# A change to a kernel

A Trainium2 kernel in Tile for eight cores. Each change is traced through the code before it is run; then its result is given, and at the end why.

## The inputs

From the reference program:

~~~python
kernel_name = 'mk_flamingo_gated_d1_seqx_r2_3cc987'
~~~

The reference program's inputs, by name, type and shape, before any split over the cores:

~~~text
x: bfloat16 [8, 512, 1024]
ctx_2048: bfloat16 [8, 512, 1024]
g_xattn: bfloat16 [1]
g_ffn: bfloat16 [1]
L0_xattn_time_decay: bfloat16 [1024]
L0_xattn_time_first: bfloat16 [1024]
L0_ffn_w1: bfloat16 [4096, 1024]
L0_ffn_b1: bfloat16 [4096]
L0_ffn_w2: bfloat16 [1024, 4096]
L0_ffn_b2: bfloat16 [1024]
~~~

## The kernel

This version passes the check below.

~~~python
import math
from contextlib import ExitStack
from concourse import bass, mybir
from concourse.libnrt import PhysicalAddress, get_dma_mask_from_physical, logical_to_physical_core_id
from concourse.masks import make_identity
F = mybir.dt.float32
FR = mybir.dt.float32r
B = mybir.dt.bfloat16
H = mybir.dt.float16
ACT = mybir.ActivationFunctionType
OP = mybir.AluOpType
AX = mybir.AxisListType.X
ENG = mybir.EngineType
EIGHT = ("core_a", "core_b", "hbm")
GROUPS = [list(range(8))]
MAGIC = 1536.0
QMAX = 127.0
C28 = 28.0 * math.log(2.0)
NEG = -1.0e30
def input_shard_spec():
    return {
        "x": (EIGHT, None, None),
        "ctx_2048": (EIGHT, None, None),
        "L0_ffn_w1": (EIGHT, None),
        "L0_ffn_w2": (EIGHT, None),
    }
def kernel(tc, ins, outs):
    nc = tc.nc
    with nc.allow_low_precision(reason="float32r, fp16 and bf16 intermediates"):
        with tc.manual_schedule(engines={ENG.PE, ENG.DVE, ENG.Activation}):
            _body(tc, nc, ins, outs[0])
def _body(tc, nc, ins, out):
    v, s, g, pe, sy = nc.vector, nc.scalar, nc.gpsimd, nc.tensor, nc.sync
    x_in, c_in = ins["x"][0], ins["ctx_2048"][0]
    w1_in, w2_in = ins["L0_ffn_w1"], ins["L0_ffn_w2"]
    with ExitStack() as st:
        P = st.enter_context(tc.sbuf_pool(name="persist", bufs=1))
        PB = st.enter_context(tc.sbuf_pool(name="pb", bufs=2))
        PS = st.enter_context(tc.psum_pool(name="ps", bufs=2))
        def bank(shape, dt, name, tag):
            return PS.tile(shape, dt, name=name, tag=tag)
        st1 = ExitStack()
        S1 = st1.enter_context(tc.sbuf_pool(name="s1", bufs=1, side="right"))
        R1 = st1.enter_context(tc.sbuf_pool(name="r1", bufs=2, side="right"))
        x = S1.tile([128, 4, 1024], B, name="x")
        ctx = S1.tile([128, 4, 1024], B, name="ctx")
        w1x = P.tile([128, 6, 1024], B, name="w1", tag="W1_3")
        w1 = w1x[:, 0:4]
        nD = w1x[:, 4:6].rearrange("p a (b f) -> p (a b) f", f=512)
        w2 = P.tile([128, 4096], B, name="w2")
        pack = P.tile([48, 128], B, name="pack")
        gb = P.tile([128, 2], B, name="gb")
        b2b = P.tile([128, 1024], B, name="b2b")
        for a in (0, 2, 1, 3):
            sy.dma_start(out=x[:, a, :], in_=x_in[a * 128 : (a + 1) * 128, :])
        sy.dma_start(out=gb[:, 0:1], in_=ins["g_xattn"][:].partition_broadcast(128))
        sy.dma_start(out=gb[:, 1:2], in_=ins["g_ffn"][:].partition_broadcast(128))
        sy.dma_start(out=pack[0:32, :], in_=ins["L0_ffn_b1"].rearrange("(a p) -> a p", p=128))
        sy.dma_start(out=pack[32:40, :], in_=ins["L0_xattn_time_decay"].rearrange("(a p) -> a p", p=128))
        sy.dma_start(out=pack[40:48, :], in_=ins["L0_xattn_time_first"].rearrange("(a p) -> a p", p=128))
        sy.dma_start(out=w1[:, 0, :], in_=w1_in[0:128, :])
        sy.dma_start(out=ctx[:], in_=c_in.rearrange("(a p) c -> p a c", p=128))
        sy.dma_start(out=w1[:, 1:4, :], in_=w1_in[128:512, :].rearrange("(a p) c -> p a c", p=128))
        own = (sy.partition_id() // 4) * 2048
        sy.dma_start(out=w2[:, 0:2048], in_=w2_in[:, bass.ds(own, 2048)])
        sy.dma_start(out=w2[:, 2048:4096], in_=w2_in[:, bass.ds(2048 - own, 2048)])
        sy.dma_start(out=b2b[:], in_=ins["L0_ffn_b2"][:].partition_broadcast(128))
        idf = P.tile([128, 128], F, name="idf")
        make_identity(nc, idf[:])
        onf = P.tile([128, 128], F, name="onf")
        g.memset(onf[:], 1.0)
        cst = P.tile([128, 4], F, name="cst")
        g.memset(cst[:, 0:1], MAGIC)
        g.memset(cst[:, 1:2], -0.5)
        g.memset(cst[:, 2:3], -MAGIC)
        g.memset(cst[:, 3:4], 2 * MAGIC)
        idb = P.tile([128, 128], B, name="idb")
        idh = P.tile([128, 128], H, name="idh")
        idn = P.tile([128, 128], H, name="idn")
        idr = P.tile([128, 128], FR, name="idr")
        onr = S1.tile([128, 128], FR, name="onr")
        mnr = S1.tile([128, 128], FR, name="mnr")
        mnb = S1.tile([128, 128], B, name="mnb")
        wrm = S1.tile([128, 512], B, name="wrm")
        v.tensor_copy(idb[:], idf[:])
        v.tensor_copy(idr[:], idf[:])
        v.tensor_copy(idh[:], idf[:])
        v.tensor_scalar(idn[:], idf[:], -1.0, None, OP.mult)
        v.tensor_copy(onr[:], onf[:])
        v.tensor_scalar(mnr[:], onf[:], 1.0 / 1024, None, OP.mult)
        v.tensor_scalar(mnb[:], onf[:], 1.0 / 1024, None, OP.mult)
        v.memset(wrm[:], 0.0)
        dif = S1.tile([128, 129], B, name="dif")
        g.memset(dif[:], 0.0)
        g.affine_select(out=dif[:], in_=dif[:], compare_op=OP.not_equal, fill=1.0, base=0,
                        pattern=[[-1, 129]], channel_multiplier=1)
        g.affine_select(out=dif[:], in_=dif[:], compare_op=OP.not_equal, fill=-1.0, base=1,
                        pattern=[[-1, 129]], channel_multiplier=1)
        S = S1.tile([128, 8, 513], F, name="S")
        g.memset(S[:, :, 0:1], NEG)
        gg = S1.tile([128, 4, 513], F, name="gg")
        g.memset(gg[:, :, 0:1], 0.0)
        def warm(n, tag, after=False, src=wrm):
            if after:
                v.memset(wrm[:, 0:2], 0.0)
            wp = bank([128, 512], F, "wp", tag)
            for i in range(n):
                pe.matmul(wp[:], idb[:], src[:, 0:512], start=True, stop=True, skip_group_check=True)
        th = P.tile([128, 2], F, name="th")
        ngr = S1.tile([128, 128], FR, name="ngr")
        gih = S1.tile([128, 128], H, name="gih")
        s.preload_act_table_set("sigmoid_and_others")
        prm = P.tile([128, 48], F, name="prm")
        b1c, uc = prm[:, 0:32], prm[:, 40:48]
        wc = P.tile([128, 8], F, name="wc")
        ew = P.tile([128, 8], F, name="ew")
        stats = S1.tile([128, 4, 2, 6], F, name="stats")
        mv = S1.tile([128, 4, 2], F, name="mv")
        rs = S1.tile([128, 4], F, name="rs")
        nm = S1.tile([128, 4], F, name="nm")
        xn = S1.tile([128, 4, 1024], FR, name="xn")
        ve = S1.tile([128, 4], F, name="ve")
        def bn(a):
            for j in range(2):
                v.bn_stats(stats[:, a, j, :], x[:, a, j * 512 : (j + 1) * 512])
            v.bn_aggr(mv[:, a, :], stats[:, a].rearrange("p j c -> p (j c)"))
            v.tensor_scalar(ve[:, a : a + 1], mv[:, a, 1:2], 0.0, 1e-5, OP.max, OP.add)
        def rstd(a, n):
            s.activation(rs[:, a : a + n], ve[:, a : a + n], ACT.Ln)
            s.activation(rs[:, a : a + n], rs[:, a : a + n], ACT.Exp, scale=-0.5)
        def nmean(eng, a, n=1):
            eng.scalar_tensor_tensor(nm[:, a : a + n], mv[:, a : a + n, 0], -1.0, rs[:, a : a + n], OP.mult, OP.mult)
        s.activation(xn[:, 2], x[:, 2], ACT.Identity, accum_out=stats[:, 2, 0, 0:1])
        s.activation(xn[:, 2], x[:, 2], ACT.Square, accum_out=stats[:, 2, 0, 1:2])
        bn(0)
        g.tensor_tensor(rs[:, 0:1], ve[:, 0:1], cst[:, 1:2], OP.pow)
        g.tensor_scalar(nm[:, 0:1], mv[:, 0, 0:1], rs[:, 0:1], -1.0, OP.mult, OP.mult)
        g.tensor_scalar(xn[:, 0], x[:, 0], rs[:, 0:1], nm[:, 0:1], OP.mult, OP.add)
        s.activation(th[:], gb[:], ACT.Tanh)
        s.preload_act_table_set("natural_log_exp_and_others")
        bn(1)
        rstd(1, 1)
        v.tensor_scalar(mv[:, 2, 0:1], stats[:, 2, 0, 0:1], 1.0 / 1024, None, OP.mult)
        v.bn_stats(stats[:, 3, 0, :], x[:, 3, 0:512])
        v.tensor_tensor(stats[:, 2, 0, 2:3], mv[:, 2, 0:1], mv[:, 2, 0:1], OP.mult)
        v.bn_stats(stats[:, 3, 1, :], x[:, 3, 512:1024])
        v.scalar_tensor_tensor(mv[:, 2, 1:2], stats[:, 2, 0, 1:2], 1.0 / 1024, stats[:, 2, 0, 2:3], OP.mult, OP.subtract)
        v.bn_aggr(mv[:, 3, :], stats[:, 3].rearrange("p j c -> p (j c)"))
        g.tensor_scalar(nm[:, 1:2], mv[:, 1, 0:1], rs[:, 1:2], -1.0, OP.mult, OP.mult)
        g.tensor_scalar(xn[:, 1], x[:, 1], rs[:, 1:2], nm[:, 1:2], OP.mult, OP.add)
        v.tensor_scalar(ve[:, 2:4], mv[:, 2:4, 1], 0.0, 1e-5, OP.max, OP.add)
        rstd(2, 2)
        pk = bank([128, 48], B, "pk", "st")
        pe.transpose(pk[:], pack[:], idb[0:48, 0:48])
        v.tensor_copy(prm[:], pk[:])
        nmean(v, 2)
        s.activation(xn[:, 2, 0:640], x[:, 2, 0:640], ACT.Identity, bias=nm[:, 2:3], scale=rs[:, 2:3])
        v.tensor_scalar(xn[:, 3], x[:, 3], mv[:, 3, 0:1], rs[:, 3:4], OP.subtract, OP.mult)
        v.tensor_scalar(xn[:, 2, 640:1024], x[:, 2, 640:1024], mv[:, 2, 0:1], rs[:, 2:3], OP.subtract, OP.mult)
        s.activation(wc[:], prm[:, 32:40], ACT.Exp)
        s.activation(ew[:], wc[:], ACT.Exp, scale=-1.0)
        sw = P.tile([128, 4, 2], F, name="sw")
        W1 = [P.tile([128, 8, 8, 128], B, name=f"W1_{a}") for a in range(2)]
        W1 += [P.tile([128, 8, 8, 128], B, name="W1_2"), None]
        sw1a = P.tile([128, 4, 8, 1], F, name="sw1a")
        wq = {}
        def w1_scale(a):
            v.tensor_reduce(sw[:, a, 0:1], w1[:, a, :], AX, OP.max, apply_absolute_value=True)
            v.tensor_scalar(sw[:, a, 0:1], sw[:, a, 0:1], 1.0 / QMAX, 1e-8, OP.mult, OP.max)
            v.reciprocal(sw[:, a, 1:2], sw[:, a, 0:1])
            wq[a] = q = PB.tile([128, 1024], H, name="q")
            g.tensor_scalar(q[:], w1[:, a], sw[:, a, 1:2], MAGIC, OP.mult, OP.add)
        def q_clamp(a):
            v.tensor_scalar(wq[a][:], wq[a][:], MAGIC - QMAX, MAGIC + QMAX, OP.max, OP.min)
        def w1_tr(a, tags):
            q = wq[a]
            ps = [bank([128, 4, 128], F, "tp", tag) for tag in tags]
            for h in range(2):
                single = h == a % 2
                for k in range(4):
                    halves = (h,) if single else (0, 1)
                    for x in halves:
                        pe.matmul(ps[h][:, k], q[:, x * 512 + k * 128 : x * 512 + k * 128 + 128],
                                  idh[:] if single and h == 0 else idn[:],
                                  start=(k == 0 and x == halves[0]), stop=(k == 3 and x == halves[-1]),
                                  skip_group_check=True)
            wq[a] = ps
        def w1_evac(a, act, wt, h):
            cols, offs = ((2, 3), (-MAGIC, 2 * MAGIC)) if a % 2 == 0 else ((3, 0), (2 * MAGIC, MAGIC))
            dst, src = wt[:, 4 * h : 4 * h + 4], wq[a][h][:]
            if act:
                s.activation(dst, src, ACT.Identity, bias=cst[:, cols[h] : cols[h] + 1])
            else:
                v.tensor_scalar(dst, src, offs[h], None, OP.add)
        def q_tr(a, tag):
            tp = bank([128, 8, 128], H, "tp", tag)
            for k in range(8):
                pe.transpose(tp[:, k], wq[a][:, k * 128 : (k + 1) * 128], idh[:])
            wq[a] = tp
        def gather(*parts):
            outs = [dst for dst, src in parts]
            with tc.collective(replica_groups=GROUPS, shared_outs=outs, sems=1) as cc:
                i = 0
                for dst, src in parts:
                    i += cc.remote_dma_broadcast_einops(dst, src, remote_sem=cc.sems[0], repeat="R p f -> S p R f")
                cc.wait_inc(cc.sems[0], i, acquire=outs)
        class Gather:
            def __init__(self, *outs):
                self.outs, self.inc = list(outs), 0
                self.block = tc.collective(replica_groups=GROUPS, shared_outs=self.outs, sems=1)
                self.cc = self.block.__enter__()
            def send(self, dst, src):
                self.inc += self.cc.remote_dma_broadcast_einops(dst, src, remote_sem=self.cc.sems[0],
                                                                repeat="R p f -> S p R f")
            def done(self):
                self.cc.wait_inc(self.cc.sems[0], self.inc, acquire=self.outs)
                self.block.__exit__(None, None, None)
        def q_evac(a, act=False):
            wt = PB.tile([128, 8, 128], B, name="wt")
            if act:
                s.activation(wt[:], wq.pop(a)[:], ACT.Identity, bias=cst[:, 2:3])
            else:
                v.tensor_scalar(wt[:], wq.pop(a)[:], MAGIC, None, OP.subtract)
            return wt
        def W1flat(a):
            return W1[a][:].rearrange("p r k f -> p r (k f)")
        def w1_parts(a, wt):
            return (sw1a[:, a], sw[:, a, 0:1]), (W1flat(a), wt[:].rearrange("p k f -> p (k f)"))
        def emit_k(ps, c, more):
            for a in range(4):
                pe.matmul(ps[:, a * 128 : (a + 1) * 128], xn[:, a, c * 128 : (c + 1) * 128], idr[:],
                          start=(a == 0), stop=(a == 3 and not more), skip_group_check=True)
        nkm = S1.tile([128, 8], F, name="nkm")
        nbs = S1.tile([128, 8], F, name="nbs")
        bg = S1.tile([128, 8], F, name="bg")
        eks, kps = {}, {}
        def kmat(c):
            kps[c] = kp = bank([128, 512], F, "kp", ("k", "k", "st")[c % 3])
            emit_k(kp, c, False)
        def kview(c):
            return xn[:, :, c * 128 : (c + 1) * 128]
        def km(c):
            kp = kps.pop(c)
            v.tensor_reduce(nkm[:, c : c + 1], kp[:], AX, OP.max, negate=True)
            ek = R1.tile([128, 512], F, name="ek", bufs=4)
            s.activation(ek[:], kp[:], ACT.Exp, bias=nkm[:, c : c + 1])
            s.copy(kview(c).bitcast(F), kp[:].rearrange("p (a f) -> p a f", a=4))
            eks[c] = ek
        def sscan(c):
            v.tensor_tensor_scan(S[:, c, 1:513], ew[:, c : c + 1].to_broadcast([128, 512]), eks.pop(c)[:], 0.0,
                                 OP.mult, OP.add)
        def ln(c):
            s.activation(S[:, c, 1:513], S[:, c, 1:513], ACT.Ln, scale=float(2.0**28))
        sss, dvs, xps, dps, pps, sqs, stat, es = {}, {}, {}, {}, {}, {}, {}, {}
        x1 = P.tile([128, 8, 512], FR, name="x1")
        def dpm(c):
            g.tensor_tensor(kview(c).bitcast(F), kview(c).bitcast(F),
                            S[:, c, 0:512].rearrange("p (a f) -> p a f", a=4), OP.subtract)
        def gates(c):
            dp = kview(c).bitcast(F)
            gc = gg[:, c % 4, 1:513].rearrange("p (a f) -> p a f", a=4)
            s.activation(gc, dp, ACT.Sigmoid, bias=bg[:, c : c + 1], scale=-1.0)
            sss[c] = R1.tile([128, 512], F, name="ss", bufs=4)
            s.activation(sss[c][:].rearrange("p (a f) -> p a f", a=4), dp, ACT.Sigmoid, bias=nbs[:, c : c + 1], scale=-1.0)
        def dvm(c):
            dvs[c] = dv = bank([128, 512], F, "dv", "dv")
            for a in range(4):
                n = 129 if a < 3 else 128
                pe.matmul(dv[:, a * 128 : a * 128 + n], ctx[:, a, c * 128 : (c + 1) * 128], dif[:, 0:n],
                          start=(a == 0), stop=(a == 3), skip_group_check=True)
        def xpm(c):
            xps[c] = xp = bank([128, 512], F, "xp", ("xp", "xp", "k", "k")[c % 4])
            n = 0
            for a in range(4):
                for lhs, rhs in ((x, idb), (ctx, gih)):
                    pe.matmul(xp[:, a * 128 : (a + 1) * 128], lhs[:, a, c * 128 : (c + 1) * 128], rhs[:],
                              start=(n == 0), stop=False, skip_group_check=True)
                    n += 1
        def escan(c):
            es[c] = e = R1.tile([128, 512], F, name="e", bufs=3)
            v.tensor_tensor_scan(e[:], gg[:, c % 4, 0:512], dvs.pop(c)[:], 0.0, OP.mult, OP.add)
        def ppm(c):
            pps[c] = pp = R1.tile([128, 512], FR, name="pp")
            eng = g if c in POOL_PP else v
            eng.tensor_tensor(pp[:], es.pop(c)[:], sss.pop(c)[:], OP.mult)
        def xfm(c):
            pe.matmul(xps[c][:], ngr[:], pps.pop(c)[:], start=False, stop=True, skip_group_check=True)
        def x1c(c):
            xp = xps.pop(c)
            sqs[c] = sq = R1.tile([128, 512], B, name="sq", bufs=4)
            s.copy(x1[:, c], xp[:])
            if c in (4, 5, 7):
                s.activation(sq[:], xp[:], ACT.Square)
            elif c == 6:
                v.tensor_tensor(sq[:], x1[:, c].bitcast(F), x1[:, c].bitcast(F), OP.mult)
            else:
                g.tensor_tensor(sq[:], x1[:, c].bitcast(F), x1[:, c].bitcast(F), OP.mult)
        def stats2(c):
            if c == 0:
                stat[0] = bank([128, 512], F, "sm", "st")
                stat[1] = bank([128, 512], F, "sq_ps", "st")
            pe.matmul(stat[0][:], mnr[:], x1[:, c], start=(c == 0), stop=(c == 7), skip_group_check=True)
            pe.matmul(stat[1][:], mnb[:], sqs.pop(c)[:], start=(c == 0), stop=(c == 7), skip_group_check=True)
        POOL_PP = (2, 5)
        v.tensor_scalar(gih[:], idf[:], th[:, 0:1], None, OP.mult)
        v.tensor_scalar(ngr[:], idf[:], th[:, 0:1], -1.0, OP.mult, OP.mult)
        kmat(0)
        kmat(1)
        kmat(2)
        for c in range(8):
            km(c)
            if c + 3 < 8:
                kmat(c + 3)
            if c >= 1:
                sscan(c - 1)
                ln(c - 1)
                dpm(c - 1)
            if c == 2:
                xpm(0)
                dvm(0)
            if c == 3:
                xpm(1)
                dvm(1)
            if c == 6:
                warm(3, "st", True)
        warm(3, "st", True)
        sscan(7)
        ln(7)
        v.scalar_tensor_tensor(nbs[:], uc, C28, nkm[:], OP.add, OP.add)
        v.scalar_tensor_tensor(bg[:], wc[:], C28, nkm[:], OP.add, OP.add)
        v.tensor_scalar(nbs[:], nbs[:], -1.0, None, OP.mult)
        v.tensor_scalar(bg[:], bg[:], -1.0, None, OP.mult)
        warm(8, "st", True)
        w1_scale(0)
        s.preload_act_table_set("sigmoid_and_others")
        dpm(7)
        for i in range(9):
            if i < 8:
                gates(i)
            if 3 <= i < 8:
                x1c(i - 3)
            if i < 8:
                escan(i)
            if 1 <= i < 7:
                dvm(i + 1)
                xpm(i + 1)
            if i in (4, 5):
                stats2(i - 4)
            if i == 7:
                w1_tr(0, ("dv", "dv"))
            if 1 <= i < 9:
                ppm(i - 1)
                xfm(i - 1)
            if i == 1:
                q_clamp(0)
            if i >= 6:
                stats2(i - 4)
        ZT = ("xp", "xp", "dv", "dv", "k", "st", "k", "st")
        zs = {}
        def z_a(c):
            zs[c] = zp = bank([128, 512], F, "zp", ZT[c])
            pe.matmul(zp[:], idr[:], x1[:, c], start=True, stop=False, skip_group_check=True)
        x1c(5)
        wt0 = PB.tile([128, 8, 128], B, name="wt")
        w1_evac(0, False, wt0, 0)
        x1c(6)
        x1c(7)
        w1_evac(0, False, wt0, 1)
        gather(*w1_parts(0, wt0))
        w1_scale(1)
        for c in (5, 6, 7):
            stats2(c)
        z_a(0)
        z_a(1)
        z_a(2)
        z_a(4)
        rst = S1.tile([128, 512], F, name="rst")
        m2 = R1.tile([128, 512], F, name="m2", tag="e", bufs=3)
        nmr = S1.tile([1, 512], FR, name="nmr")
        s.activation(m2[:], stat[0][:], ACT.Square)
        s.preload_act_table_set("natural_log_exp_and_others")
        v.tensor_tensor(rst[:], stat[1][:], m2[:], OP.subtract)
        v.tensor_scalar(rst[:], rst[:], 0.0, 1e-5, OP.max, OP.add)
        v.tensor_scalar(nmr[:], stat[0][0:1, :], -1.0, None, OP.mult)
        q_clamp(1)
        am = S1.tile([128, 8], F, name="am")
        xh = S1.tile([128, 8, 512], F, name="xh", tag="S")
        azs = {}
        def absz(c):
            if c == 3 or c >= 5:
                z_a(c)
            pe.matmul(zs[c][:], onr[0:1, :], nmr[:], start=False, stop=True, skip_group_check=True)
            azs[c] = az = R1.tile([128, 512], F, name="az", tag="ek", bufs=4)
            s.activation(az[:], zs[c][:], ACT.Abs)
        s.activation(rst[:], rst[:], ACT.Ln)
        s.activation(rst[:], rst[:], ACT.Exp, scale=-0.5)
        absz(0)
        absz(1)
        for c in range(8):
            if c >= 2:
                absz(c)
            az = azs.pop(c)
            v.tensor_tensor_reduce(az[:], az[:], rst[:], 1.0, 0.0, OP.mult, OP.max, am[:, c : c + 1])
        z0 = R1.tile([128, 512], F, name="z0", tag="e", bufs=3)
        s.copy(z0[:], zs[4][:])
        zc = {4: z0}
        for c in (7, 6, 5):
            zc[c] = R1.tile([128, 512], F, name="zc", tag="ss", bufs=4)
            s.copy(zc[c][:], zs[c][:])
            g.tensor_tensor(xh[:, c], zc[c][:], rst[:], OP.mult)
        g.tensor_tensor(xh[:, 4], zc[4][:], rst[:], OP.mult)
        def scale_send(cols, name, tag):
            loc = P.tile([128, 1], F, name=name + "l")
            v.tensor_reduce(loc[:], cols, AX, OP.max)
            bp = bank([128, 128], F, "bp", tag)
            pe.matmul(bp[:], loc[:].to_broadcast([128, 128]), idf[:], start=True, stop=True)
            v.tensor_reduce(loc[:], bp[:], AX, OP.max)
            al = P.tile([128, 8, 1], F, name=name + "a")
            gather((al[:], loc[:]))
            return al
        def scale_recv(al, name):
            sc = P.tile([128, 2], F, name=name + "s")
            v.tensor_reduce(sc[:, 0:1], al[:].rearrange("p r f -> p (r f)"), AX, OP.max)
            v.tensor_scalar(sc[:, 0:1], sc[:, 0:1], 1.0 / QMAX, 1e-8, OP.mult, OP.max)
            v.reciprocal(sc[:, 1:2], sc[:, 0:1])
            return sc
        def xhm(c):
            v.tensor_tensor(xh[:, c], zc.get(c, zs[c])[:], rst[:], OP.mult)
        s.preload_act_table_set("gelu_and_others")
        al = scale_send(am[:], "gx", "k")
        w1_tr(1, ("st", "st"))
        warm(6, "k")
        for c in (3, 2):
            zc[c] = R1.tile([128, 512], F, name="zc", tag="ek", bufs=4)
            s.copy(zc[c][:], zs[c][:])
            g.tensor_tensor(xh[:, c], zc[c][:], rst[:], OP.mult)
        xhm(0)
        wt1 = PB.tile([128, 8, 128], B, name="wt")
        w1_evac(1, False, wt1, 0)
        w1_evac(1, True, wt1, 1)
        gather(*w1_parts(1, wt1))
        warm(4, "k")
        sx = scale_recv(al, "gx")
        xq = P.tile([128, 8, 512], B, name="xq")
        ssc = P.tile([128, 2, 4, 8], F, name="ssc")
        def xq_a(eng, c, n):
            t = R1.tile([128, 2, 512], H, name="xq16", tag="ss", bufs=4)[:, 0:n]
            if eng is s:
                s.activation(t, xh[:, c : c + n], ACT.Identity, bias=cst[:, 0:1], scale=sx[:, 1:2])
            else:
                eng.tensor_scalar(t, xh[:, c : c + n], sx[:, 1:2], MAGIC, OP.mult, OP.add)
            return t, c, n
        def xq_b(t, c, n):
            v.tensor_scalar(t, t, MAGIC - QMAX, MAGIC + QMAX, OP.max, OP.min)
        def xq_c(t, c, n):
            v.tensor_scalar(xq[:, c : c + n], t, MAGIC, None, OP.subtract)
        def xq_d(k, t):
            v.tensor_tensor(nD[:, k], xq[:, k + 4], xq[:, k], OP.subtract)
        a7 = xq_a(v, 7, 1)
        a6 = xq_a(s, 6, 1)
        xq_b(*a7)
        xq_c(*a7)
        a4 = xq_a(s, 4, 1)
        xq_b(*a6)
        xq_c(*a6)
        a5 = xq_a(s, 5, 1)
        xhm(1)
        xq_b(*a4)
        xq_c(*a4)
        a0 = xq_a(v, 0, 1)
        a1 = xq_a(s, 1, 1)
        xq_b(*a5)
        xq_c(*a5)
        a3 = xq_a(s, 3, 1)
        a2 = xq_a(s, 2, 1)
        for t in (a0, a1, a3, a2):
            xq_b(*t)
            xq_c(*t)
            xq_d(t[1], t)
        st1.close()
        S2 = st.enter_context(tc.sbuf_pool(name="s2", bufs=1, side="right"))
        R2 = st.enter_context(tc.sbuf_pool(name="r2", bufs=2, side="right"))
        HT = [S2.tile([128, 8, 512], F, name="h0")]
        hm = P.tile([128, 33], F, name="hm")
        HT.append(W1[0][:].rearrange("p r k f -> p r (k f)").bitcast(F))
        TAGS = ("k", "dv", "xp", "st")
        sw2 = P.tile([128, 6], F, name="sw2")
        frow = S2.tile([128, 8, 128], F, name="frow")
        WD = S2.tile([128, 2, 8, 8, 128], B, name="WD", tag="WD")
        WX = S2.tile([128, 2, 8, 8, 128], B, name="WX")
        xb = [S2.tile([128, 1024], B, name=f"xb{a}") for a in range(3)]
        def w2_part(a):
            v.tensor_reduce(sw2[:, a : a + 1], w2[:, a * 1024 : (a + 1) * 1024], AX, OP.max, apply_absolute_value=True)
        def w2_scale():
            v.tensor_reduce(sw2[:, 4:5], sw2[:, 0:4], AX, OP.max)
            v.tensor_scalar(sw2[:, 4:5], sw2[:, 4:5], 1.0 / QMAX, 1e-8, OP.mult, OP.max)
            v.reciprocal(sw2[:, 5:6], sw2[:, 4:5])
        rows = {}
        def w2_dg():
            rows[0] = dg = P.tile([128, 128], F, name="dg", tag="dg")
            v.tensor_scalar(dg[:], idf[:], sw2[:, 4:5], None, OP.mult)
        def w2_row(tag):
            rows[1] = bp = bank([128, 128], F, "bp", tag)
            pe.matmul(bp[:], onf[:], rows[0][:], start=True, stop=True)
        def w2_row2():
            row = P.tile([128, 128], F, name="row", tag="dg")
            v.tensor_copy(row[:], rows[1][:])
            rows[2] = row
        def w2_q(a):
            wq[4 + a] = q = PB.tile([128, 1024], H, name="q")
            s.activation(q[:], w2[:, a * 1024 : (a + 1) * 1024], ACT.Identity, bias=cst[:, 0:1], scale=sw2[:, 5:6])
        def w2_diff(c):
            v.tensor_tensor(wq[6 + c][:], wq[6 + c][:], wq[4 + c][:], OP.subtract)
        def w2_send(a):
            if a < 2:
                wt, dst = q_evac(4 + a, a == 0), WD[:, a]
            else:
                wt, dst = PB.tile([128, 8, 128], B, name="wt"), WX[:, a - 2]
                s.copy(wt[:], wq.pop(4 + a)[:])
            return dst.rearrange("p r k f -> p r (k f)"), wt[:].rearrange("p k f -> p (k f)")
        def b2s():
            v.tensor_scalar(b2b[:], b2b[:], th[:, 1:2], None, OP.mult)
        xt = {}
        def xbt(n, tag):
            a, j = n // 2, n % 2
            if len(xb) == a:
                xb.append(PB.tile([128, 1024], B, name=f"xb{a}", tag="q"))
            xt[n] = tp = bank([128, 4, 128], FR, "tpx", tag)
            for c in range(4):
                pe.transpose(tp[:, c], x1[:, j * 4 + c, a * 128 : (a + 1) * 128], idr[:])
        def xbc(n, dve=False):
            a, j = n // 2, n % 2
            dst, src = xb[a][:, j * 512 : (j + 1) * 512], xt.pop(n)[:].bitcast(F).rearrange("p c f -> p (c f)")
            if dve:
                v.tensor_copy(dst, src)
            else:
                s.copy(dst, src)
        nY1, Y6x, Y7x = (R2.tile([128, 4, 256], B, name="yx", tag="h16", bufs=3) for n in range(3))
        WS = WD[:, 1].rearrange("p r k f -> p (r k f)")
        nDc = WS[:, 0:2048].rearrange("p (k f) -> p k f", k=4)
        XS = [[WS[:, 2048 + (4 * b + n) * 512 : 2560 + (4 * b + n) * 512].rearrange("p (k f) -> p k f", k=4)
               for n in range(4)] for b in range(2)]
        pairs = [((0, n), (1, n)) for n in range(4, 8)] + [((1, n), (1, n + 2)) for n in range(2)]
        pairs += [((2, n), (3, n)) for n in range(8)]
        LAST = len(pairs) - 1
        def Bx(k, q):
            return xq[:, 4 * k : 4 * k + 4, q * 256 : (q + 1) * 256]
        def scales(a):
            v.tensor_scalar(ssc[:, 0, a], sw1a[:, a, :, 0], sx[:, 0:1], None, OP.mult)
            v.tensor_scalar(ssc[:, 1, a], sw1a[:, a, :, 0], sx[:, 0:1], -1.0, OP.mult, OP.mult)
        def Ax(a, r, h):
            return W1[a][:, r, 4 * h : 4 * h + 4]
        def A00(p):
            (a, r), _ = pairs[p]
            return XS[p % 2][3] if a == 1 else Ax(a, r, 0)
        def nS0(p):
            (a, r), _ = pairs[p]
            return Ax(a, r, 0 if a == 1 else 1)
        ps0 = [bank([128, 512], F, "mm", TAGS[r]) for r in range(4)]
        for n, k in enumerate((7, 6, 4, 5, 0, 1, 3, 2)):
            for r in range(4):
                pe.matmul(ps0[r][:], W1[0][:, r, k, :], (nD if k < 4 else xq)[:, k, :], start=(n == 0), stop=(n == 7))
        def gelu0(r):
            s.activation(HT[0][:, r], ps0[r][:], ACT.Gelu, bias=b1c[:, r * 4 : r * 4 + 1], scale=ssc[:, 1, 0, r : r + 1])
        b01, b10 = {}, {}
        def half_mm(ps, lhs, rhs, start, stop):
            for k in range(4):
                pe.matmul(ps[:], lhs[:, k, :], rhs[:, k, :], start=start and k == 0, stop=stop and k == 3,
                          skip_group_check=True)
        def hquad(t, q):
            return HT[t[0]][:, t[1], q * 256 : (q + 1) * 256]
        def hgelu(t, q, src, neg):
            a, r = t
            it = r * 4 + a
            s.activation(hquad(t, q), src, ACT.Gelu, bias=b1c[:, it : it + 1], scale=ssc[:, neg, a, r : r + 1])
        def pair_x(p, eng=g):
            (a, r), (b, q) = pairs[p]
            x1_, x6_, x7_, a00 = XS[p % 2]
            if a == 1:
                v.tensor_tensor(a00, Ax(a, r, 1), Ax(a, r, 0), OP.subtract)
            eng.tensor_tensor(x1_, Ax(b, q, 1), A00(p), OP.subtract)
            eng.tensor_tensor(x6_, x1_, Ax(b, q, 0), OP.subtract)
            eng.tensor_tensor(x7_, x1_, nS0(p), OP.subtract)
        def pair_a(p):
            t0, t1 = pairs[p]
            b01[p] = bank([128, 256], F, "mm", "k")
            b10[p] = bank([128, 256], F, "mm", "dv")
            b11 = bank([128, 256], F, "mm", "xp")
            d = nD if p < 2 else nDc
            half_mm(b01[p], A00(p), d[:, :, 256:512], True, False)
            half_mm(b10[p], Ax(*t1, 1), d[:, :, 0:256], True, False)
            half_mm(b11, XS[p % 2][0], nY1, True, True)
            e = hquad(t0, 0)
            s.copy(e, b01[p][:])
            v.tensor_tensor(e, e, b10[p][:], OP.add)
            v.tensor_tensor(e, b11[:], e, OP.subtract)
        def pair_b(p):
            t0, t1 = pairs[p]
            half_mm(b01[p], nS0(p), Bx(1, 1), False, False)
            half_mm(b10[p], Ax(*t1, 0), Bx(0, 0), False, False)
            hgelu(t0, 1, b01[p][:], 1)
            hgelu(t1, 0, b10[p][:], 1)
        def pair_c(p):
            t0, t1 = pairs[p]
            half_mm(b10[p], XS[p % 2][1], Y6x, False, True)
            half_mm(b01[p], XS[p % 2][2], Y7x, False, True)
            e = hquad(t0, 0)
            v.tensor_tensor(hquad(t1, 1), e, b10.pop(p)[:], OP.add)
            v.tensor_tensor(e, e, b01.pop(p)[:], OP.add)
        def pair_gelu(p):
            t0, t1 = pairs[p]
            hgelu(t1, 1, hquad(t1, 1), 0)
            hgelu(t0, 0, hquad(t0, 0), 0)
        def hmax(col, src):
            v.tensor_reduce(hm[:, col : col + 1], src, AX, OP.max, apply_absolute_value=True)
        def pair_max(p):
            (a, r), (b, q) = pairs[p]
            hmax(5 + 2 * p, HT[b][:, q])
            hmax(4 + 2 * p, HT[a][:, r])
        G = {}
        def w1_first():
            W1[3] = P.tile([128, 8, 8, 128], B, name="W1_3", tag="W1_3")
            G[0] = Gather(sw1a[:, 2], W1flat(2), sw1a[:, 3], W1flat(3))
        def w1_more(a):
            wt = PB.tile([128, 8, 128], B, name="wt")
            for h in range(2):
                w1_evac(a, True, wt, h)
            for part in w1_parts(a, wt):
                G[0].send(*part)
        def w2_first():
            G[1] = Gather(frow[:], *(x[:, n].rearrange("p r k f -> p r (k f)") for x, n in ((WD, 0), (WX, 0), (WX, 1))))
        pside = {
            0: lambda: (w1_tr(2, ("st", "st")), q_clamp(3), w1_first(), w1_more(2)),
            1: lambda: (w1_tr(3, ("st", "st")), w1_more(3), w2_part(0)),
            2: lambda: w2_part(1),
            3: lambda: (w2_part(2), G[0].done()),
            4: lambda: (w2_part(3), scales(2), scales(3), w2_scale(), w2_dg()),
            5: lambda: (w2_row("st"), w2_q(0), w2_q(2), q_clamp(4)),
            6: lambda: (w2_row2(), q_clamp(6), w2_diff(0), q_tr(4, "st"), w2_first(), G[1].send(*w2_send(0))),
            7: lambda: (q_tr(6, "st"), G[1].send(frow[:], rows[2][:]), G[1].send(*w2_send(2))),
            8: lambda: (w2_q(3), b2s()),
            9: lambda: (w2_q(1), q_clamp(7)),
            10: lambda: (q_clamp(5), w2_diff(1), q_tr(7, "st")),
            11: lambda: G[1].send(*w2_send(3)),
            LAST: lambda: G[1].done(),
        }
        scales(0)
        s.copy(nDc, nD)
        g.tensor_tensor(Y7x[:], Bx(1, 0), Bx(1, 1), OP.add)
        g.tensor_tensor(Y6x[:], Bx(0, 0), Bx(0, 1), OP.add)
        w1_scale(2)
        v.scalar_tensor_tensor(nY1[:], Bx(0, 0), -1.0, Bx(1, 1), OP.mult, OP.subtract)
        pair_x(0, v)
        pair_x(1)
        gelu0(0)
        gelu0(1)
        pair_a(0)
        scales(1)
        q_clamp(2)
        gelu0(2)
        gelu0(3)
        pair_b(0)
        w1_scale(3)
        for n in range(4):
            hmax(n, HT[0][:, n])
        for p in range(LAST + 1):
            if p < LAST:
                if p == 5:
                    HT.append(P.tile([128, 8, 512], F, name="h2", tag="W1_1"))
                    HT.append(W1[2][:].rearrange("p r k f -> p r (k f)").bitcast(F))
                pair_a(p + 1)
            else:
                hmax(30, hquad(pairs[p][0], 1))
                for n in range(4):
                    xbt(n, TAGS[(1 + n) % 4])
            if p:
                pair_gelu(p - 1)
            pair_c(p)
            if p + 2 <= LAST:
                pair_x(p + 2, v if p == 4 else g)
            if p < LAST:
                pair_b(p + 1)
            if p:
                pair_max(p - 1)
            if p in pside:
                pside[p]()
        pair_gelu(LAST)
        for n in range(4):
            xbc(n)
        hmax(31, HT[3][:, 7])
        hmax(32, HT[2][:, 7, 0:256])
        warm(3, "st", src=b2b)
        al2 = scale_send(hm[:], "gh", "k")
        for n in range(4, 8):
            xbt(n, TAGS[(1 + n) % 4])
            xbc(n, n == 7)
        q_tr(5, "st")
        gather(w2_send(1))
        warm(4, "st", src=b2b)
        sh = scale_recv(al2, "gh")
        V = [HT[a][:].bitcast(B).rearrange("p r (t f) -> p r t f", t=2) for a in range(4)]
        EE = P.tile([128, 4, 4, 128], F, name="EE", tag="w2")
        E = [EE[:, n] for n in range(4)]
        X1 = P.tile([128, 2, 4, 8, 128], B, name="X1", tag="x1")
        pieces = [(0, 512, 512), (1, 512, 512), (2, 0, 512), (3, 0, 512)]
        pieces += [(a, c, 256) for a in (2, 3) for c in (512, 768)] + [(a, c, 256) for a in (0, 1) for c in (0, 256)]
        own_out, evs = {}, {}
        def ev_tile(pool, tag, ns):
            e = pool.tile([128, 8 * sum(pieces[n][2] for n in ns)], B, name="ev", tag=tag)
            at = 0
            for n in ns:
                w = pieces[n][2]
                own_out[n] = e[:, at : at + w]
                evs[n] = e[:, at + w : at + 8 * w].rearrange("p (r f) -> p r f", r=7)
                at += 8 * w
        def A(a, t, k):
            return V[a][:, k * 4 : k * 4 + 4, t, 0:256]
        def Y5(a):
            return V[a][:, 0:4, 0, 256:512]
        def Y2(a):
            return V[a][:, 0:4, 1, 256:512]
        def Y1(a):
            return V[a][:, 4:8, 0, 256:512]
        h16 = {}
        def qa(eng, a, t, k, r0=0, n=4):
            src = HT[a][:, k * 4 + r0 : k * 4 + r0 + n, t * 256 : (t + 1) * 256]
            h16[a, t, k, r0] = d = R2.tile([128, 4, 256], H, name="h16", bufs=3)[:, 0:n]
            if eng is s:
                s.activation(d, src, ACT.Identity, bias=cst[:, 0:1], scale=sh[:, 1:2])
            else:
                v.tensor_scalar(d, src, sh[:, 1:2], MAGIC, OP.mult, OP.add)
        def qb(a, t, k, r0=0, n=4):
            d = h16[a, t, k, r0]
            v.tensor_scalar(d, d, MAGIC - QMAX, MAGIC + QMAX, OP.max, OP.min)
        def qc(a, t, k, r0=0, n=4):
            v.tensor_scalar(A(a, t, k)[:, r0 : r0 + n], h16.pop((a, t, k, r0)), MAGIC, None, OP.subtract)
        KK = [(a, rr) for a in range(4) for rr in range(4)]
        def step(ps, lhs, rhs, j, a, rr, start, stop, cols=slice(0, 4)):
            it = rr * 4 + a
            pe.matmul(ps[:], lhs(a)[:, rr, j * 128 : (j + 1) * 128], rhs(it // 8)[:, cols, it % 8, :],
                      start=start, stop=stop, skip_group_check=True)
        def product(pss, lhs, rhs, start=True, stop=True, js=(0, 1), cols=slice(0, 4), inter=False):
            seq = [(j, kk) for kk in KK for j in js] if inter else [(j, kk) for j in js for kk in KK]
            for j, (a, rr) in seq:
                step(pss[j], lhs, rhs, j, a, rr, start and (a, rr) == (0, 0), stop and (a, rr) == (3, 3), cols)
        def r4(ps):
            return ps[:].rearrange("p (r f) -> p r f", f=128)
        def fin(n, ps, add=None):
            a, h0, w = pieces[n]
            nb, b0 = w // 128, h0 // 128
            fr = frow[:, b0 : b0 + nb, :]
            tmp = PB.tile([128, 4, 128], F, name="tmp", tag="wt")[:, 0:nb]
            o = own_out[n].rearrange("p (r f) -> p r f", f=128)
            xr = xb[a][:, h0 : h0 + w].rearrange("p (r f) -> p r f", f=128)
            if add is not None:
                v.tensor_tensor(tmp, r4(ps), add, OP.add)
                v.tensor_tensor(tmp, tmp, fr, OP.mult)
            else:
                v.tensor_tensor(tmp, r4(ps), fr, OP.mult)
            v.tensor_tensor(o, tmp, xr, OP.add)
        def to_root(cc, sems, ns, first):
            for arm in tc.SwitchCoreId([ENG.Pool, ENG.SP], n=256):
                me = arm.logical % 8
                top = logical_to_physical_core_id(arm.logical - me, arm.node_id_4, trn_type="TRN2")
                if me:
                    pa = PhysicalAddress.from_phys(top, node_id=arm.node_id_4)
                    mask = get_dma_mask_from_physical(int(arm) % 128, top)
                    for n, sem in zip(ns, sems):
                        cc.remote_dma(evs[n][:, me - 1, :], own_out[n], remote_sem=sem,
                                      pid=pa.pnc, routing_id=pa.rid, dma_engine_mask=mask)
                else:
                    if first:
                        cc.wait_entry_barrier(synchronizes=[evs[ns[0]]])
                    senders = [logical_to_physical_core_id(arm.logical + r, arm.node_id_4, trn_type="TRN2")
                               for r in range(1, 8)]
                    total = sum(bin(get_dma_mask_from_physical(p, top)).count("1") for p in senders)
                    for n, sem in zip(ns, sems):
                        a, h0, w = pieces[n]
                        rows = slice(a * 128, (a + 1) * 128)
                        sy.dma_start(out=out[0, rows, h0 : h0 + w], in_=own_out[n])
                        cc.wait_inc(sem, total, acquire=[evs[n]])
                        sy.dma_start(out=out[1:8, rows, h0 : h0 + w].rearrange("r p c -> p r c"), in_=evs[n])
        def pair(tag):
            return [bank([128, 512], F, "mm", tag) for j in range(2)]
        v.memset(X1[:, :, :, 0, 0:1], 0.0)
        for n in range(8):
            g.tensor_tensor(X1[:, n // 4, n % 4], WD[:, n // 4, n % 4], WD[:, n // 4, 4 + n % 4], OP.add)
        qa(v, 0, 0, 0, 0, 1)
        qa(s, 0, 0, 0, 1, 1)
        qb(0, 0, 0, 0, 1)
        qa(s, 0, 0, 0, 2, 2)
        qc(0, 0, 0, 0, 1)
        qb(0, 0, 0, 1, 1)
        qc(0, 0, 0, 1, 1)
        for r0, n in ((2, 2),):
            qb(0, 0, 0, r0, n)
            qc(0, 0, 0, r0, n)
        frow2 = frow[:].rearrange("p r f -> p (r f)")
        for a, r0, n in ((1, 0, 2), (1, 2, 2), (2, 0, 4), (3, 0, 4)):
            qa(s, a, 0, 0, r0, n)
            qb(a, 0, 0, r0, n)
            qc(a, 0, 0, r0, n)
        c3 = pair("k")
        product(c3, lambda a: A(a, 0, 0), lambda c: WX[:, c, 4:8], stop=False, inter=True)
        v.tensor_scalar(frow2, frow2, th[:, 1:2], sh[:, 0:1], OP.mult, OP.mult)
        for a in range(4):
            qa(s, a, 1, 1)
            qb(a, 1, 1)
            qc(a, 1, 1)
        for j in range(2):
            s.copy(E[j], r4(c3[j]))
        c4 = pair("dv")
        product(c4, lambda a: A(a, 1, 1), lambda c: WX[:, c, 0:4], stop=False)
        for n in range(8):
            c, q = n // 4, n % 4
            g.tensor_tensor(WX[:, c, 4 + q], WX[:, c, 4 + q], X1[:, c, q], OP.add)
        for a in range(4):
            v.tensor_tensor(xb[a][:], xb[a][:], b2b[:], OP.add)
            qa(s, a, 0, 1)
            qb(a, 0, 1)
            qc(a, 0, 1)
            v.tensor_tensor(Y5(a), A(a, 0, 0), A(a, 0, 1), OP.add)
        for j in range(2):
            v.tensor_tensor(E[j], E[j], r4(c4[j]), OP.add)
        product(c3, Y5, lambda c: WD[:, c, 4:8], start=False)
        for a in range(4):
            qa(s, a, 1, 0)
            qb(a, 1, 0)
            qc(a, 1, 0)
            v.tensor_tensor(Y2(a), A(a, 1, 0), A(a, 1, 1), OP.add)
        for a in range(4):
            v.tensor_tensor(Y1(a), A(a, 0, 0), A(a, 1, 1), OP.add)
        product(c4, Y2, lambda c: WD[:, c, 0:4], start=False)
        ev_tile(P, "W1_3", (0, 1))
        for j in range(2):
            fin(j, c3[j])
            v.tensor_tensor(E[2 + j], E[j], r4(c3[j]), OP.subtract)
        with tc.collective(replica_groups=GROUPS, shared_outs=[evs[0], evs[1]], sems=3) as cc:
            passed = cc.remote_sem_update_broadcast(cc.sems[2]).ins
            to_root(cc, cc.sems[:2], range(2), False)
            cc.wait_inc(cc.sems[2], passed.remote_sem_inc(), acquire=[evs[0]])
        for n in range(4):
            g.tensor_tensor(WX[:, 0, n], WX[:, 0, n], X1[:, 0, n], OP.add)
        for a in range(4):
            v.tensor_tensor(A(a, 1, 0), A(a, 1, 0), A(a, 0, 0), OP.subtract)
        for a in range(4):
            v.tensor_tensor(A(a, 0, 1), A(a, 0, 1), A(a, 1, 1), OP.subtract)
        c1 = [bank([128, 256], F, "mm", tag) for tag in ("xp", "xp", "st", "st")]
        for n in range(4):
            product({n // 2: c1[n]}, Y1, lambda c: X1[:, c], stop=False, js=(n // 2,),
                    cols=slice(n % 2 * 2, n % 2 * 2 + 2))
        ev_tile(S2, "WD", range(2, 8))
        ev_tile(P, "W1_3", range(8, 12))
        def add1(n):
            e = E[2 + n // 2][:, n % 2 * 2 : n % 2 * 2 + 2]
            v.tensor_tensor(e, e, r4(c1[n]), OP.add)
        fin(2, c4[0])
        add1(0)
        add1(1)
        v.tensor_tensor(E[0], E[0], r4(c4[0]), OP.subtract)
        fin(3, c4[1])
        v.tensor_tensor(E[1], E[1], r4(c4[1]), OP.subtract)
        for n in range(2):
            v.tensor_tensor(WX[:, 1, n], WX[:, 1, n], X1[:, 1, n], OP.add)
        add1(2)
        for n in range(2, 4):
            v.tensor_tensor(WX[:, 1, n], WX[:, 1, n], X1[:, 1, n], OP.add)
        add1(3)
        def scaled(n, a, c):
            v.tensor_tensor(E[n], E[n], frow[:, c : c + 4, :], OP.mult)
            v.tensor_tensor(E[n], E[n], xb[a][:, c * 128 : c * 128 + 512].rearrange("p (r f) -> p r f", f=128), OP.add)
        def half(n, b0, ps, e):
            c = pieces[n][1] // 128
            tmp = PB.tile([128, 4, 128], F, name="tmp", tag="wt")[:, 0:2]
            v.tensor_tensor(tmp, ps, frow[:, c : c + 2, :], OP.mult)
            v.tensor_tensor(own_out[n].rearrange("p (r f) -> p r f", f=128), tmp, e[:, b0 : b0 + 2], OP.add)
        with tc.collective(replica_groups=GROUPS, shared_outs=[evs[n] for n in range(2, 12)], sems=10) as cc:
            to_root(cc, cc.sems[0:2], (2, 3), True)
            scaled(0, 2, 4)
            scaled(1, 3, 4)
            for n in range(4, 8):
                j, b0 = (n - 4) // 2, n % 2 * 2
                product({j: c1[n - 4]}, lambda a: A(a, 1, 0), lambda c: WX[:, c, 4:8], start=False, js=(j,),
                        cols=slice(b0, b0 + 2))
                half(n, b0, r4(c1[n - 4]), E[j])
                if b0:
                    scaled(2 + j, j, 0)
                to_root(cc, cc.sems[n - 2 : n - 1], (n,), False)
            for n in range(8, 12):
                j, b0 = (n - 8) // 2, n % 2 * 2
                ps = bank([128, 256], F, "mm", "k" if n < 10 else "dv")
                product({j: ps}, lambda a: A(a, 0, 1), lambda c: WX[:, c, 0:4], js=(j,), cols=slice(b0, b0 + 2))
                half(n, b0, r4(ps), E[2 + j])
                to_root(cc, cc.sems[n - 2 : n - 1], (n,), False)
~~~

## The check

Each version is built for the chip and then run in the instruction-level simulator with its race detector on. The run must end, and the outputs must be finite and agree with the reference within bounds. A version can fail by a data race, a semaphore race, a deadlock, NaN or inf, wrong values, a read of memory that it has not written, or a refusal by the build. The simulator fills memory that was never written with NaN and refuses most reads of bytes that still belong to an earlier tile. Tile gives a tile its slot at its first write; tiles of one tag take their slots in the order in which the code first writes them, while other ready work may be reordered; a deadlock over slots is found when the kernel is built.

## Change 1, to the kernel above

~~~diff
--- before.py
+++ after.py
@@ -168,8 +168,11 @@
             v.tensor_reduce(sw[:, a, 0:1], w1[:, a, :], AX, OP.max, apply_absolute_value=True)
             v.tensor_scalar(sw[:, a, 0:1], sw[:, a, 0:1], 1.0 / QMAX, 1e-8, OP.mult, OP.max)
             v.reciprocal(sw[:, a, 1:2], sw[:, a, 0:1])
+            if a < 2:
+                w1_q(a, g)
+        def w1_q(a, eng):
             wq[a] = q = PB.tile([128, 1024], H, name="q")
-            g.tensor_scalar(q[:], w1[:, a], sw[:, a, 1:2], MAGIC, OP.mult, OP.add)
+            eng.tensor_scalar(q[:], w1[:, a], sw[:, a, 1:2], MAGIC, OP.mult, OP.add)
         def q_clamp(a):
             v.tensor_scalar(wq[a][:], wq[a][:], MAGIC - QMAX, MAGIC + QMAX, OP.max, OP.min)
         def w1_tr(a, tags):
@@ -508,7 +511,8 @@
             rows[2] = row
         def w2_q(a):
             wq[4 + a] = q = PB.tile([128, 1024], H, name="q")
-            s.activation(q[:], w2[:, a * 1024 : (a + 1) * 1024], ACT.Identity, bias=cst[:, 0:1], scale=sw2[:, 5:6])
+            v.tensor_scalar(q[:], w2[:, a * 1024 : (a + 1) * 1024], sw2[:, 5:6], MAGIC, OP.mult, OP.add)
+            q_clamp(4 + a)
         def w2_diff(c):
             v.tensor_tensor(wq[6 + c][:], wq[6 + c][:], wq[4 + c][:], OP.subtract)
         def w2_send(a):
@@ -535,7 +539,7 @@
                 v.tensor_copy(dst, src)
             else:
                 s.copy(dst, src)
-        nY1, Y6x, Y7x = (R2.tile([128, 4, 256], B, name="yx", tag="h16", bufs=3) for n in range(3))
+        Y1x, Y6x, Y7x = (R2.tile([128, 4, 256], B, name="yx", tag="h16", bufs=3) for n in range(3))
         WS = WD[:, 1].rearrange("p r k f -> p (r k f)")
         nDc = WS[:, 0:2048].rearrange("p (k f) -> p k f", k=4)
         XS = [[WS[:, 2048 + (4 * b + n) * 512 : 2560 + (4 * b + n) * 512].rearrange("p (k f) -> p k f", k=4)
@@ -545,9 +549,9 @@
         LAST = len(pairs) - 1
         def Bx(k, q):
             return xq[:, 4 * k : 4 * k + 4, q * 256 : (q + 1) * 256]
-        def scales(a):
-            v.tensor_scalar(ssc[:, 0, a], sw1a[:, a, :, 0], sx[:, 0:1], None, OP.mult)
-            v.tensor_scalar(ssc[:, 1, a], sw1a[:, a, :, 0], sx[:, 0:1], -1.0, OP.mult, OP.mult)
+        def scales(a, n=1):
+            v.tensor_scalar(ssc[:, 0, a : a + n], sw1a[:, a : a + n, :, 0], sx[:, 0:1], None, OP.mult)
+            v.tensor_scalar(ssc[:, 1, a : a + n], sw1a[:, a : a + n, :, 0], sx[:, 0:1], -1.0, OP.mult, OP.mult)
         def Ax(a, r, h):
             return W1[a][:, r, 4 * h : 4 * h + 4]
         def A00(p):
@@ -573,11 +577,12 @@
             a, r = t
             it = r * 4 + a
             s.activation(hquad(t, q), src, ACT.Gelu, bias=b1c[:, it : it + 1], scale=ssc[:, neg, a, r : r + 1])
+        def pair_00(p):
+            (a, r), _ = pairs[p]
+            v.tensor_tensor(XS[p % 2][3], Ax(a, r, 1), Ax(a, r, 0), OP.subtract)
         def pair_x(p, eng=g):
             (a, r), (b, q) = pairs[p]
-            x1_, x6_, x7_, a00 = XS[p % 2]
-            if a == 1:
-                v.tensor_tensor(a00, Ax(a, r, 1), Ax(a, r, 0), OP.subtract)
+            x1_, x6_, x7_, _ = XS[p % 2]
             eng.tensor_tensor(x1_, Ax(b, q, 1), A00(p), OP.subtract)
             eng.tensor_tensor(x6_, x1_, Ax(b, q, 0), OP.subtract)
             eng.tensor_tensor(x7_, x1_, nS0(p), OP.subtract)
@@ -589,11 +594,11 @@
             d = nD if p < 2 else nDc
             half_mm(b01[p], A00(p), d[:, :, 256:512], True, False)
             half_mm(b10[p], Ax(*t1, 1), d[:, :, 0:256], True, False)
-            half_mm(b11, XS[p % 2][0], nY1, True, True)
+            half_mm(b11, XS[p % 2][0], Y1x, True, True)
             e = hquad(t0, 0)
             s.copy(e, b01[p][:])
             v.tensor_tensor(e, e, b10[p][:], OP.add)
-            v.tensor_tensor(e, b11[:], e, OP.subtract)
+            v.tensor_tensor(e, e, b11[:], OP.add)
         def pair_b(p):
             t0, t1 = pairs[p]
             half_mm(b01[p], nS0(p), Bx(1, 1), False, False)
@@ -605,8 +610,8 @@
             half_mm(b10[p], XS[p % 2][1], Y6x, False, True)
             half_mm(b01[p], XS[p % 2][2], Y7x, False, True)
             e = hquad(t0, 0)
-            v.tensor_tensor(hquad(t1, 1), e, b10.pop(p)[:], OP.add)
-            v.tensor_tensor(e, e, b01.pop(p)[:], OP.add)
+            v.tensor_tensor(hquad(t1, 1), b10.pop(p)[:], e, OP.subtract)
+            v.tensor_tensor(e, b01.pop(p)[:], e, OP.subtract)
         def pair_gelu(p):
             t0, t1 = pairs[p]
             hgelu(t1, 1, hquad(t1, 1), 0)
@@ -630,45 +635,51 @@
         def w2_first():
             G[1] = Gather(frow[:], *(x[:, n].rearrange("p r k f -> p r (k f)") for x, n in ((WD, 0), (WX, 0), (WX, 1))))
         pside = {
-            0: lambda: (w1_tr(2, ("st", "st")), q_clamp(3), w1_first(), w1_more(2)),
-            1: lambda: (w1_tr(3, ("st", "st")), w1_more(3), w2_part(0)),
+            0: lambda: (w1_tr(3, ("st", "st")), w1_more(3), pair_00(4), pair_00(5)),
+            1: lambda: w2_part(0),
             2: lambda: w2_part(1),
             3: lambda: (w2_part(2), G[0].done()),
-            4: lambda: (w2_part(3), scales(2), scales(3), w2_scale(), w2_dg()),
-            5: lambda: (w2_row("st"), w2_q(0), w2_q(2), q_clamp(4)),
-            6: lambda: (w2_row2(), q_clamp(6), w2_diff(0), q_tr(4, "st"), w2_first(), G[1].send(*w2_send(0))),
-            7: lambda: (q_tr(6, "st"), G[1].send(frow[:], rows[2][:]), G[1].send(*w2_send(2))),
-            8: lambda: (w2_q(3), b2s()),
-            9: lambda: (w2_q(1), q_clamp(7)),
-            10: lambda: (q_clamp(5), w2_diff(1), q_tr(7, "st")),
-            11: lambda: G[1].send(*w2_send(3)),
+            4: lambda: (scales(2, 2), w2_part(3)),
+            5: lambda: (w2_scale(), w2_q(0)),
+            6: lambda: (w2_q(2), w2_diff(0), q_tr(4, "st")),
+            7: lambda: (w2_first(), G[1].send(*w2_send(0)), q_tr(6, "st"), w2_dg()),
+            8: lambda: (G[1].send(*w2_send(2)), w2_q(3), w2_row("st")),
+            9: lambda: (w2_row2(), G[1].send(frow[:], rows[2][:]), w2_q(1), w2_diff(1)),
+            10: lambda: (q_tr(7, "st"), b2s(), hmax(0, HT[0][:, 0])),
+            11: lambda: (G[1].send(*w2_send(3)), hmax(1, HT[0][:, 1]), hmax(2, HT[0][:, 2])),
+            12: lambda: hmax(3, HT[0][:, 3]),
             LAST: lambda: G[1].done(),
         }
         scales(0)
-        s.copy(nDc, nD)
-        g.tensor_tensor(Y7x[:], Bx(1, 0), Bx(1, 1), OP.add)
         g.tensor_tensor(Y6x[:], Bx(0, 0), Bx(0, 1), OP.add)
         w1_scale(2)
-        v.scalar_tensor_tensor(nY1[:], Bx(0, 0), -1.0, Bx(1, 1), OP.mult, OP.subtract)
+        v.tensor_tensor(Y1x[:], Bx(0, 0), Bx(1, 1), OP.add)
+        w1_q(2, v)
+        q_clamp(2)
         pair_x(0, v)
         pair_x(1)
         gelu0(0)
+        pair_a(0)
+        v.tensor_tensor(Y7x[:], Bx(1, 0), Bx(1, 1), OP.add)
+        scales(1)
         gelu0(1)
-        pair_a(0)
-        scales(1)
-        q_clamp(2)
-        gelu0(2)
         gelu0(3)
         pair_b(0)
+        gelu0(2)
+        w1_tr(2, ("st", "st"))
         w1_scale(3)
-        for n in range(4):
-            hmax(n, HT[0][:, n])
+        w1_q(3, v)
+        q_clamp(3)
+        v.tensor_copy(nDc, nD)
         for p in range(LAST + 1):
             if p < LAST:
                 if p == 5:
                     HT.append(P.tile([128, 8, 512], F, name="h2", tag="W1_1"))
                     HT.append(W1[2][:].rearrange("p r k f -> p r (k f)").bitcast(F))
                 pair_a(p + 1)
+                if p == 0:
+                    w1_first()
+                    w1_more(2)
             else:
                 hmax(30, hquad(pairs[p][0], 1))
                 for n in range(4):
@@ -677,7 +688,7 @@
                 pair_gelu(p - 1)
             pair_c(p)
             if p + 2 <= LAST:
-                pair_x(p + 2, v if p == 4 else g)
+                pair_x(p + 2)
             if p < LAST:
                 pair_b(p + 1)
             if p:
~~~

### Trace

1. Hunks in order.
- `w1_scale` loses its q write. `w1_q(a, eng)` now does it, called inside for `a < 2` on `g` (tag `q`, bufs 2).
- `w2_q` moves from ACT to DVE and clamps itself.
- `nY1` becomes `Y1x` (tag `h16`).
- `scales(a, n)` spans `n` rows of `sw1a`/`ssc`.
- `pair_00` takes over the `a00` write to `XS[p % 2][3]`.
- `pair_a` and `pair_c` change signs.
- `pside` is rescheduled: tags `st`, `q`, `wt`, `dg`, and gathers `G[0]`, `G[1]`.
- The preamble is reordered, and `w1_first`/`w1_more(2)` move into the loop at `p == 0`.
- `pair_x(6)` moves from DVE to Pool.

2. Do the signs still agree? The old `nY1` was -1·Bx(0,0) - Bx(1,1) = -Y1, and the old e was `b11 - e` = -(X·Y1) - (b01+b10). The new e is b01+b10+X·Y1, which is the old one negated. Old outputs were e+b10 and e+b01. New ones are `b10.pop(p)[:], e, OP.subtract` and `b01.pop(p)[:], e, OP.subtract`, giving the same values. The first reads e into another quadrant, and only the second overwrites e. Each has one PSUM operand, which the Trainium skill's PSUM page allows on VectorE. Y1 reaches at most 254 in magnitude, exact in bf16. Closed.

3. Does every q exist, clamped, before it is transposed? For a=0,1, `w1_scale` calls `w1_q(a, g)` and the old `q_clamp(0)`, `q_clamp(1)` remain. For a=2: `w1_scale(2)`, `w1_q(2, v)`, `q_clamp(2)`, then `w1_tr(2)`. For a=3: `w1_scale(3)`, `w1_q(3, v)`, `q_clamp(3)` before the loop, then `w1_tr(3)` in `pside[0]`. The removed clamps of 4..7 are covered by `q_clamp(4 + a)` in `w2_q`. The operands, a [128,1] fp32 pointer and an immediate with fp16 output to SBUF, are legal on DVE, and rounding near 1536 in fp16 is to integers as before.

4. Can tag `q` (two slots) lock? Order: q0, q1, q2, q3, q4, q6, q7, q5, xb3. q2 needs `w1_tr(0)` and q3 needs `w1_tr(1)`, both long issued. q4 (p=5) needs `w1_tr(2)`, before the loop. q6 (p=6) needs `w1_tr(3)` (p=0). q7 (p=8) needs q4's last read, `q_tr(4)` at p=6, after `w2_diff(0)`. q5 (p=9) needs `q_tr(6)` at p=7. xb3 needs `q_tr(7)` at p=10. Each release is earlier in code. `w2_diff(1)` at p=9 finds `wq[7]` and `wq[5]` still SBUF tiles, and `wq[4]` becomes a PSUM tile only after `w2_diff(0)`.

5. PSUM slots of `st`. `ps0[3]` holds one, and `w1_tr(2)` needs two. `gelu0(3)` precedes it and waits for the ps0 matmuls and `scales(0)`. `w1_tr(3)` needs `w1_more(2)`'s ACT evacuations, issued earlier at p=0. Then `q_tr(4)` p=6, `q_tr(6)` p=7, row p=8 (after the q4 evacuation at p=7), `q_tr(7)` p=10 (after `w2_send(2)` at p=8), and `xbt(2)` at p=13 (after `w2_row2` at p=9). No wait points forward.

6. Does postponing `gelu0(2)` lock `xp`? `pair_a(0)`'s b11 takes the other `xp` slot, and no further `xp` slot is needed before `pair_a(1)`. On ACT `gelu0(2)` follows `pair_b(0)`'s hgelus, whose PE work is queued before `w1_tr(2)` and `pair_a(1)`. In `k` and `dv`, `pair_a(1)` needs `gelu0(0)` and `gelu0(1)`, also earlier. `hgelu((1,4))` needs `ssc` row 1: `scales(1)` is issued on DVE before `pair_b(0)`. Closed.

7. Is nD overwritten by W1[3], which shares tag `W1_3`? Readers are `pair_a(0)`, `pair_a(1)` (`d = nD if p < 2 else nDc`), the `nDc` copy, and `w1_q(3, v)` for the w1 part. All stand before `w1_first()`, which follows `pair_a(p + 1)` at p=0. From `pair_a(2)` on, nDc is read, written by DVE before the loop. Remote arrival is under `shared_outs`, so the tile's release gates it. Closed.

8. Y7x is now written after `pair_a(0)` on DVE, and its first reader is `pair_c(0)`. Y1x is written before `pair_a(0)`, its first reader. Three `h16` slots hold three tiles, so the changed first-write order costs nothing.

9. Who writes `XS[p%2][3]` before use? Pairs 4 and 5 have a=1: `pair_00(4)` fills XS[0][3] and `pair_00(5)` fills XS[1][3] at p=0. Pairs 0..3 have a=0, so `A00` reads W1[0], and nothing overwrites those bytes. `pair_x(4)` on Pool (p=2) and `pair_a(4)` (p=3) read later, and W1[1] is already gathered. WD[:,1] is outside `G[1]`'s outs until `gather(w2_send(1))` after the loop.

10. `pair_x(6)` on Pool at p=4 reads W1[2] and W1[3], after `G[0].done()` in `pside[3]`. It touches SBUF only, which suits Pool. Its XS[0] targets were last read by `pair_c(4)`, just before it, a dependency Tile tracks. `scales(2, 2)` at p=4 writes [128,2,8] from `sw1a[:, 2:4, :, 0]`, the same shape. The first use is `pair_b(6)` at p=5.

11. `G[1]`: entered at p=7 before its first send. Sends are part 0 (p=7), part 2 (p=8), frow (p=9), part 3 (p=11), and done at LAST=13. The dg tile (p=7) is read by the row matmul (p=8), and row takes its slot (p=9). `w2_scale` (p=5) precedes dg. The `wt` tag order is unchanged: 2, 3, then 0, 2, 3.

12. Maxima: columns 0..3 move to p=10, 11, 11, 12. Pairs fill 4..29 and the tail fills 30..32, all before `scale_send(hm[:])`. HT[0] rows 0..3 are not rewritten in the loop. Key 12 does not collide with LAST.

13. Forecast: no fault was met. The riskiest new access is the remote write into W1[3] over nD so early in the loop. It is closed by `w1_first()` standing after `pair_a(p + 1)` and after `v.tensor_copy(nDc, nD)`. The version should pass.

Verdict before the run: it passes the check (chance of passing: 88 in 100).

### Result

The version passed the check.

## Why change 1 passed

A near version read memory that it had not written, or went out of bounds:

~~~text
concourse.bass_interp.WorkerFailure: Worker process crashed during simulation: 1 (exit code 1), 2 (exit code 1), 3 (exit code 1), 4 (exit code 1), 5 (exit code 1), 6 (exit code 1), 7 (exit code 1), 8 (exit code 1)
Worker 1 raised RuntimeError: Attempt to read data for sbuf tensor ssc_739 (id: 115) accessed memory that's uninitialized
(The other workers' errors are in this exception's `raised`, and on stderr.)
~~~

From that version to this one (the hunks that bear on the fault; 2 others are left out):

~~~diff
--- before.py
+++ after.py
@@ -550,7 +550,7 @@
         def Bx(k, q):
             return xq[:, 4 * k : 4 * k + 4, q * 256 : (q + 1) * 256]
-        def scales(a):
-            v.tensor_scalar(ssc[:, 0, a], sw1a[:, a, :, 0], sx[:, 0:1], None, OP.mult)
-            v.tensor_scalar(ssc[:, 1, a], sw1a[:, a, :, 0], sx[:, 0:1], -1.0, OP.mult, OP.mult)
+        def scales(a, n=1):
+            v.tensor_scalar(ssc[:, 0, a : a + n], sw1a[:, a : a + n, :, 0], sx[:, 0:1], None, OP.mult)
+            v.tensor_scalar(ssc[:, 1, a : a + n], sw1a[:, a : a + n, :, 0], sx[:, 0:1], -1.0, OP.mult, OP.mult)
         def Ax(a, r, h):
             return W1[a][:, r, 4 * h : 4 * h + 4]
@@ -635,16 +636,17 @@
             G[1] = Gather(frow[:], *(x[:, n].rearrange("p r k f -> p r (k f)") for x, n in ((WD, 0), (WX, 0), (WX, 1))))
         pside = {
-            0: lambda: (w1_tr(3, ("st", "st")), w1_more(3), hmax(0, HT[0][:, 0])),
-            1: lambda: (hmax(1, HT[0][:, 1]), w2_part(0)),
-            2: lambda: (hmax(2, HT[0][:, 2]), w2_part(1)),
-            3: lambda: (hmax(3, HT[0][:, 3]), w2_part(2), G[0].done()),
-            4: lambda: (w2_part(3), w2_scale()),
-            5: lambda: (w2_q(0), w2_dg(), scales(2), scales(3)),
-            6: lambda: (w2_q(2), w2_diff(0), w2_row("st"), q_tr(4, "st")),
-            7: lambda: (w2_first(), G[1].send(*w2_send(0)), q_tr(6, "st"), w2_row2()),
-            8: lambda: (G[1].send(frow[:], rows[2][:]), G[1].send(*w2_send(2)), w2_q(3)),
-            9: lambda: (w2_q(1), w2_diff(1)),
-            10: lambda: (q_tr(7, "st"), b2s()),
-            11: lambda: G[1].send(*w2_send(3)),
+            0: lambda: (w1_tr(3, ("st", "st")), w1_more(3), pair_00(4), pair_00(5)),
+            1: lambda: w2_part(0),
+            2: lambda: w2_part(1),
+            3: lambda: (w2_part(2), G[0].done()),
+            4: lambda: (scales(2, 2), w2_part(3)),
+            5: lambda: (w2_scale(), w2_q(0)),
+            6: lambda: (w2_q(2), w2_diff(0), q_tr(4, "st")),
+            7: lambda: (w2_first(), G[1].send(*w2_send(0)), q_tr(6, "st"), w2_dg()),
+            8: lambda: (G[1].send(*w2_send(2)), w2_q(3), w2_row("st")),
+            9: lambda: (w2_row2(), G[1].send(frow[:], rows[2][:]), w2_q(1), w2_diff(1)),
+            10: lambda: (q_tr(7, "st"), b2s(), hmax(0, HT[0][:, 0])),
+            11: lambda: (G[1].send(*w2_send(3)), hmax(1, HT[0][:, 1]), hmax(2, HT[0][:, 2])),
+            12: lambda: hmax(3, HT[0][:, 3]),
             LAST: lambda: G[1].done(),
         }
~~~

The access that the near version broke is the GELU scale `ssc` for tiles 2 and 3. `pairs[6]` is `((2, 0), (3, 0))`, so `pair_b(6)` is the first call whose `hgelu` reads `ssc[:, neg, a, r : r + 1]` with a of 2 and 3. The loop issues it at p = 5 as `pair_b(p + 1)`, before `pside[p]()` of the same trip.

This version writes both rows in `4: lambda: (scales(2, 2), w2_part(3))`, one trip earlier. The source rows `sw1a[:, 2:4]` are acquired by `G[0].done()` in entry 3, one trip earlier again.

The near version put `scales(2), scales(3)` in entry 5, after `pair_b(6)` had been issued, so nothing had written those rows. Its message names `ssc_739` as uninitialized, which fits. It gives neither row nor reader; by the order of the printed loop, `hgelu` in `pair_b(6)` is the first to read those rows.

The deciding rule comes from the code and the check: a write later in the code cannot supply an earlier read, and a read of memory that the version has not written can fail the check. The widened `scales(a, n)` covers rows 2 and 3 in one call per sign. Not run: the kernel on a chip.

The trace in hindsight. The forecast was right. Step 10 decided it: `scales(2, 2)` at p=4, first use `pair_b(6)` at p=5.

Step 7 is false in "Readers are `pair_a(0)`, `pair_a(1)`", the `nDc` copy and `w1_q(3, v)`: the `ps0` matmuls also read nD for k < 4, and `w1_scale(2)`, `w1_q(2, v)` and `w1_scale(3)` read w1. All of these also precede `w1_first()`, so its finding stands.

Step 9 is false in "nothing overwrites those bytes": `HT[1]` is a float view of `W1[0]`, and `pair_b(0)`'s `hgelu` writes `HT[1][:, 4]` over it, after `pair_a(0)` has read `A00(0)`.

Step 10 is false for one of three tiles in "Its XS[0] targets were last read by `pair_c(4)`": `pair_c(4)` reads XS[0][1] and XS[0][2], while XS[0][0] was last read by `pair_a(4)`, one trip earlier. Both reads precede `pair_x(6)`, so its finding stands.

Step 13 ranks W1[3] as riskiest; the near run points to `ssc`.

To carry over. When set-up calls move between entries of a per-trip side table, check each against the reads that the loop issues ahead of that table; here `pair_b(p + 1)` runs before `pside[p]()`, so scales for pair 6 must be written by entry 4.
